# A change to a kernel

A Trainium2 kernel in Tile for eight cores. Each change is traced through the code before it is run; then its result is given, and at the end why.

## The reference

~~~python
import numpy as np
import jax
import jax.numpy as jnp
def _softmax(x, axis=-1):
    return jax.nn.softmax(x, axis=axis)
def _gelu(x):
    return jax.nn.gelu(x, approximate=True)
def _silu(x):
    return jax.nn.silu(x)
def _sigmoid(x):
    return jax.nn.sigmoid(x)
def _layernorm(x, axis=-1, eps=1e-05):
    m = jnp.mean(x, axis=axis, keepdims=True)
    v = jnp.var(x, axis=axis, keepdims=True)
    return (x - m) / jnp.sqrt(v + eps)
def _scatter_add(tgt, idx, src, axis=0):
    return tgt.at[idx].add(src)
def _segment_sum(src, seg, n):
    return jax.ops.segment_sum(src, seg, n)
kernel_name = 'mk_seq_postln_d1_jaxref_r8_2de4f1'
def setup_float32(seed: int=0):
    np.random.seed(seed)
    _w = jnp.asarray
    def _L0_attn_setup():
        import jax, jax.numpy as jnp
        import numpy as np
        B, S, D = (8, 512, 128)
        H, DK, DV, L = (8, 64, 64, 32)
        key = jax.random.key(0)
        ks = jax.random.split(key, 6)
        x = jax.random.normal(ks[0], (B, S, D), dtype=jnp.float32)
        sd = 1.0 / np.sqrt(D)
        Wq = jax.random.normal(ks[1], (D, H * DK), dtype=jnp.float32) * sd
        Wk = jax.random.normal(ks[2], (D, H * DK), dtype=jnp.float32) * sd
        Wv = jax.random.normal(ks[3], (D, H * DV), dtype=jnp.float32) * sd
        betas = jax.random.normal(ks[4], (1, H, 1, DV), dtype=jnp.float32)
        Wo = jax.random.normal(ks[5], (H * DV, D), dtype=jnp.float32) * (1.0 / np.sqrt(H * DV))
        return {'x': x, 'Wq': Wq, 'Wk': Wk, 'Wv': Wv, 'betas': betas, 'Wo': Wo}
    _L0_attn_in = _L0_attn_setup()
    def _L0_ffn_setup():
        import jax, jax.numpy as jnp
        import numpy as np
        B, S, H, F, E = (4, 256, 128, 512, 8)
        key = jax.random.key(0)
        ks = jax.random.split(key, 8)
        s = 1.0 / np.sqrt(H)
        sf = 1.0 / np.sqrt(F)
        return {'x': jax.random.normal(ks[0], (B, S, H), jnp.float32), 'wr': jax.random.uniform(ks[1], (H, E), jnp.float32, -s, s), 'br': jax.random.uniform(ks[2], (E,), jnp.float32, -s, s), 'w1': jax.random.uniform(ks[3], (E, H, F), jnp.float32, -s, s), 'b1': jax.random.uniform(ks[4], (E, F), jnp.float32, -s, s), 'w2': jax.random.uniform(ks[5], (E, F, H), jnp.float32, -sf, sf), 'b2': jax.random.uniform(ks[6], (E, H), jnp.float32, -sf, sf)}
    _L0_ffn_in = _L0_ffn_setup()
    _d = {'L0_attn_x': _L0_attn_in['x'], 'L0_attn_Wq': _L0_attn_in['Wq'], 'L0_attn_Wk': _L0_attn_in['Wk'], 'L0_attn_Wv': _L0_attn_in['Wv'], 'L0_attn_betas': _L0_attn_in['betas'], 'L0_attn_Wo': _L0_attn_in['Wo'], 'L0_ffn_wr': _L0_ffn_in['wr'], 'L0_ffn_br': _L0_ffn_in['br'], 'L0_ffn_w1': _L0_ffn_in['w1'], 'L0_ffn_b1': _L0_ffn_in['b1'], 'L0_ffn_w2': _L0_ffn_in['w2'], 'L0_ffn_b2': _L0_ffn_in['b2']}
    _x0 = _d['L0_attn_x']
    _d['L0_attn_x'] = jax.random.normal(jax.random.fold_in(jax.random.key(0), 1), (1, 2048, 128), dtype=_x0.dtype)
    del _x0
    return _d
def reference_float32(L0_attn_x, L0_attn_Wq, L0_attn_Wk, L0_attn_Wv, L0_attn_betas, L0_attn_Wo, L0_ffn_wr, L0_ffn_br, L0_ffn_w1, L0_ffn_b1, L0_ffn_w2, L0_ffn_b2):
    def _L0_attn_ref(x, Wq, Wk, Wv, betas, Wo):
        import jax, jax.numpy as jnp
        import numpy as np
        B, S, D = (8, 512, 128)
        H, DK, DV, L = (8, 64, 64, 32)
        b, s, d = x.shape
        n_seq = s // L
        xs = x.reshape(b, n_seq, L, d)
        def proj(W, dh):
            p = xs @ W
            return p.reshape(b, n_seq, L, H, dh).transpose(1, 0, 3, 2, 4)
        q = proj(Wq, DK)
        k = proj(Wk, DK)
        v = proj(Wv, DV)
        scale = 1.0 / np.sqrt(DK)
        gate = jax.nn.sigmoid(betas)
        mem0 = jnp.zeros((b, H, DK, DV), dtype=x.dtype)
        z0 = jnp.ones((b, H, DK, 1), dtype=x.dtype) / DK
        def step(carry, inp):
            mem, z = carry
            q_s, k_s, v_s = inp
            sq = jax.nn.elu(q_s) + 1.0
            att_mem = sq @ mem / (sq @ z)
            sk = jax.nn.elu(k_s) + 1.0
            mem = mem + jnp.einsum('bhlk,bhlv->bhkv', sk, v_s)
            z = z + sk.sum(axis=-2, keepdims=True).transpose(0, 1, 3, 2)
            att_dot = jax.nn.softmax(jnp.einsum('bhik,bhjk->bhij', q_s, k_s) * scale, axis=-1)
            att = att_dot @ v_s
            att = gate * att_mem + (1.0 - gate) * att
            return ((mem, z), att)
        _, outs = jax.lax.scan(step, (mem0, z0), (q, k, v))
        out = outs.transpose(1, 0, 3, 2, 4).reshape(b, s, H * DV)
        return out @ Wo
    def _L0_ffn_ref(x, wr, br, w1, b1, w2, b2):
        import jax, jax.numpy as jnp
        import numpy as np
        B, S, H, F, E = (4, 256, 128, 512, 8)
        scores = jnp.einsum('bsh,he->bse', x, wr) + br
        expert_id = jnp.argmax(scores, axis=-1)
        h = jnp.einsum('bsh,ehf->ebsf', x, w1) + b1[:, None, None, :]
        h = jax.nn.gelu(h, approximate=False)
        y = jnp.einsum('ebsf,efh->ebsh', h, w2) + b2[:, None, None, :]
        one_hot = jax.nn.one_hot(expert_id, E, dtype=x.dtype)
        out = jnp.einsum('ebsh,bse->bsh', y, one_hot)
        return out
    x = L0_attn_x
    x = _layernorm(x + _L0_attn_ref(x, L0_attn_Wq, L0_attn_Wk, L0_attn_Wv, L0_attn_betas, L0_attn_Wo), axis=-1)
    x = _layernorm(x + _L0_ffn_ref(x, L0_ffn_wr, L0_ffn_br, L0_ffn_w1, L0_ffn_b1, L0_ffn_w2, L0_ffn_b2), axis=-1)
    return x
_drawn_inputs = setup_float32
def setup_float32(seed=0):
    import zlib
    import numpy as np
    out = dict(_drawn_inputs(seed))
    spreads = {}
    factors = {'L0_ffn_b1': 3.144}
    for name, (base, spread) in spreads.items():
        noise = np.random.default_rng([zlib.crc32(name.encode()), seed]).standard_normal(out[name].shape)
        drawn = base * np.exp(spread * noise) if base else spread * noise
        out[name] = jnp.asarray(drawn.astype(out[name].dtype))
    for name, factor in factors.items():
        out[name] = (out[name] * factor).astype(out[name].dtype)
    return out
def setup_inputs():
    return {k: jnp.asarray(v).astype(jnp.bfloat16) for k, v in setup_float32(0).items()}
def reference(**inputs):
    out = reference_float32(**{k: v.astype(jnp.float32) for k, v in inputs.items()})
    return jax.tree.map(lambda v: v.astype(jnp.bfloat16), out)
~~~

## The kernel

This version passes the check below.

~~~python
import numpy as np
import ml_dtypes
import concourse.bass as bass
from concourse import mybir
BF = mybir.dt.bfloat16
F32 = mybir.dt.float32
U32 = mybir.dt.uint32
AF = mybir.ActivationFunctionType
ALU = mybir.AluOpType
AX = mybir.AxisListType
def input_shard_spec():
    return {"L0_attn_x": (None, ("core_a", "core_b", "hbm"), None)}
def _consts():
    p = np.arange(128)
    ident = np.eye(128, dtype=np.float32)
    cen = np.concatenate([ident - 1.0 / 128.0, np.zeros((128, 8), np.float32), np.full((128, 4), 1.0 / 128.0, np.float32)], axis=1)
    ktab = np.where(p[:, None, None] == p[None, None, :], np.arange(8, dtype=np.float32)[None, :, None], 99.0)
    ktab = np.broadcast_to(ktab, (128, 8, 128)).reshape(128, 1024)
    iota = np.broadcast_to(np.arange(128, dtype=np.float32)[None, :], (128, 128))
    z0 = np.zeros((128, 4, 65), np.float32)
    z0[:, :, 64] = 1.0 / 64.0
    win = np.zeros((128, 15, 128), np.float32)
    win[:, 8:] = ident[:, None, :]
    bf = ml_dtypes.bfloat16
    misc = np.concatenate([cen, z0.reshape(128, 260), iota], axis=1)
    return ident.astype(bf), misc.astype(bf), ktab.astype(bf), win.reshape(128, 1920).astype(bf)
def kernel(tc, ins, outs):
    nc = tc.nc
    x, out = ins["L0_attn_x"], outs[0]
    c_id, c_misc, c_k, c_win = _consts()
    d_id = nc.inline_tensor(c_id, name="cst_id")
    d_misc = nc.inline_tensor(c_misc, name="cst_misc")
    d_k = nc.inline_tensor(c_k, name="cst_k")
    d_win = nc.inline_tensor(c_win, name="cst_win")
    PE = nc.tensor
    V = nc.vector
    S = nc.scalar
    G = nc.gpsimd
    SY = nc.sync
    with tc.sbuf_pool(name="sb", bufs=1) as sb, tc.psum_pool(name="ps", bufs=1) as ps, tc.manual_schedule():
        PS = ps.tile([128, 4096], F32, offset=0, name="PS")
        def R(b, c0, n):
            return PS[:, b * 512 + c0:b * 512 + c0 + n]
        def RB(b, c0, n):
            return R(b, c0, n // 2).bitcast(BF)
        def R2(b, c0, n):
            return PS[:, b * 512:b * 512 + 1024].rearrange("p (r f) -> p r f", r=2)[:, :, c0:c0 + n]
        def T(shape, name, dt=BF):
            return sb.tile(shape, dt, name=name)
        def T2(shape, name, dt=BF):
            return [sb.tile(shape, dt, name=f"{name}{t}") for t in range(2)]
        xt = T([128, 2, 128], "xt")
        wq = T([128, 512], "wq")
        wk = T([128, 512], "wk")
        wv = T([128, 512], "wv")
        wo = T([128, 4, 128], "wo")
        bet = T([128, 4], "bet")
        wr = T([128, 8], "wr")
        brb = T([128, 8], "brb")
        w1 = T([128, 8, 512], "w1")
        w2 = T([128, 8, 512], "w2")
        b1p = T([128, 512], "b1p")
        b2p = T([128, 128], "b2p")
        idt = T([128, 128], "idt")
        misc = T([128, 528], "misc")
        ktab = T([128, 1024], "ktab")
        dg = T([128, 8, 128], "dg")
        ident = idt[:]
        cen = misc[:, 0:128]
        cmat = misc[:, 0:136]
        z0 = misc[:, 140:400]
        iota = misc[:, 400:528]
        SY.dma_start(out=xt[:], in_=x[0].rearrange("(t p) f -> p t f", p=128))
        S.dma_start(out=idt[:], in_=d_id[:, :])
        SY.dma_start(out=wk[:], in_=ins["L0_attn_Wk"][:, :])
        S.dma_start(out=wv[:], in_=ins["L0_attn_Wv"][:, :])
        SY.dma_start(out=wq[:], in_=ins["L0_attn_Wq"][:, :])
        SY.dma_start(out=bet[:], in_=ins["L0_attn_betas"][0, :, 0, :].rearrange("(c r) d -> (r d) c", r=2))
        SY.dma_start(out=wo[:], in_=ins["L0_attn_Wo"][:, :].rearrange("(c p) f -> p c f", p=128))
        SY.dma_start(out=wr[:], in_=ins["L0_ffn_wr"][:, :])
        SY.dma_start(out=misc[:], in_=d_misc[:, :])
        S.preload_act_table_set("natural_log_exp_and_others")
        inv = T([128, 128], "inv")
        zer = T([128, 260], "zer")
        vg = T2([128, 8, 65], "vg")
        V.memset(inv[:], 1.0 / 128.0)
        ones = T([128, 128], "ones")
        V.memset(ones[:], 1.0)
        V.memset(zer[:], 0.0)
        for t in range(2):
            V.memset(vg[t][:, :, 64:65], 1.0)
        pid = G.partition_id()
        G.dma_start(out=dg[:].rearrange("p a b -> p (a b)"), in_=d_win[:, bass.ds(pid * 128, 1024)])
        G.memset(b1p[:], 0.0)
        G.memset(b2p[:], 0.0)
        SY.dma_start(out=ktab[:], in_=d_k[:, :])
        SY.dma_start(out=brb[:], in_=ins["L0_ffn_br"][:].partition_broadcast(128))
        SY.dma_start(out=b1p[0:8, :], in_=ins["L0_ffn_b1"][:, :])
        SY.dma_start(out=b2p[0:8, :], in_=ins["L0_ffn_b2"][:, :])
        w1d = ins["L0_ffn_w1"][:, :, :].rearrange("e d f -> d e f")
        w2d = ins["L0_ffn_w2"][:, :, :].rearrange("e (p c) h -> p e (c h)", c=4)
        ones4 = ones[:].unsqueeze(1).to_broadcast([128, 4, 128])
        def fill(b, n):
            for _ in range(n):
                PE.matmul(R(b, 0, 512).rearrange("p (a f) -> p a f", a=4), inv[:], ones4, start=True, stop=True)
        def addone(b):
            PE.matmul(R(b, 0, 512).rearrange("p (a f) -> p a f", a=4), inv[:], ones4, start=True, stop=False, skip_group_check=True)
        TK = [slice(0, 128), slice(128, 256)]
        def f4(ap):
            return ap.rearrange("p (a f) -> p a f", a=4)
        fill(7, 3)
        addone(2)
        addone(3)
        for t in range(2):
            PE.transpose(RB(0, 64 * t, 128), xt[:, t, :], ident)
        xT = T([128, 256], "xT")
        V.tensor_copy(xT[:], RB(0, 0, 256))
        sk = T2([128, 512], "sk")
        ek = T2([128, 512], "ek")
        for t in range(2):
            PE.matmul(R(2 + t, 0, 512), xT[:, TK[t]], wk[:], start=False, stop=True, skip_group_check=True)
        for t in range(2):
            PE.matmul(R(4 + t, 0, 512), xT[:, TK[t]], wv[:], start=True, stop=True)
        def v3(t):
            return R(4 + t, 0, 512).rearrange("p (h d) -> p h d", h=8)
        for t in range(2):
            S.activation(ek[t][:], R(2 + t, 0, 512), AF.Exp, bias=-1.0)
            V.scalar_tensor_tensor(sk[t][:], ek[t][:], 1.0, R(2 + t, 0, 512), ALU.min, ALU.max)
        for t in range(2):
            S.activation(vg[t][:, :, 0:64], v3(t), AF.Copy)
        kT = T2([128, 4, 128], "kT")
        qT = T2([128, 4, 128], "qT")
        eq = T2([128, 4, 128], "eq")
        sqT = T2([128, 4, 128], "sqT")
        def proj_k(t):
            for pr in range(4):
                PE.matmul(R(1, pr * 128, 128), wk[:, pr * 128:pr * 128 + 128], xT[:, TK[t]], start=True, stop=True)
        def proj_q(t):
            addone(0)
            for pr in range(4):
                PE.matmul(R(0, pr * 128, 128), wq[:, pr * 128:pr * 128 + 128], xT[:, TK[t]], start=False, stop=(pr == 3), skip_group_check=True)
        def copy_k(t):
            S.activation(kT[t][:], f4(R(1, 0, 512)), AF.Copy)
        def copy_q(t):
            S.activation(qT[t][:], f4(R(0, 0, 512)), AF.Copy, bias=-1.0)
        def exp_q(t):
            S.activation(eq[t][:], f4(R(0, 0, 512)), AF.Exp, bias=-1.0)
        def sq(t):
            V.scalar_tensor_tensor(sqT[t][:], eq[t][:], 1.0, f4(R(0, 0, 512)), ALU.min, ALU.max)
        proj_k(0)
        proj_q(0)
        copy_k(0)
        copy_q(0)
        exp_q(0)
        gate = T([128, 4], "gate", F32)
        gat1 = T([128, 4], "gat1", F32)
        clo = T([128, 8], "clo")
        woT = T([128, 4, 128], "woT")
        wof = T([128, 4, 128], "wof", F32)
        wsm = T([128, 4, 9], "wsm", F32)
        ohf = T2([128, 8], "ohf", F32)
        woa = T2([128, 4, 136], "woa")
        wol = T2([128, 4, 8], "wol")
        def gates():
            S.activation(gate[:], bet[:], AF.Exp, scale=-1.0)
        def gates2():
            V.tensor_scalar(gate[:], gate[:], 1.0, None, ALU.add)
            V.reciprocal(gate[:], gate[:])
            V.tensor_scalar(gat1[:], gate[:], -1.0, 1.0, ALU.mult, ALU.add)
        def wo_tr():
            for c in range(4):
                PE.transpose(RB(7, 64 * c, 128), wo[:, c, :], ident)
            PE.matmul(R(6, 260, 8), cen, wr[:], start=True, stop=True)
        def wr_copy():
            V.tensor_copy(misc[:, 128:136], R(6, 260, 8))
            V.tensor_tensor(clo[:], R(6, 260, 8), misc[:, 128:136], ALU.subtract)
        def wo_copy():
            S.activation(woT[:], RB(7, 0, 512).rearrange("p (a f) -> p a f", a=4), AF.Copy)
        def wo_mul():
            for c in range(4):
                o = R(6, 272 + c * 16, 9)
                PE.matmul(o, woT[:, c, :], misc[:, 128:137], start=True, stop=False, skip_group_check=True)
                PE.matmul(o[:, 0:8], woT[:, c, :], clo[:], start=False, stop=True, skip_group_check=True)
        def wo_f():
            S.activation(wsm[:], R(6, 272, 64).rearrange("p (a f) -> p a f", a=4)[:, :, 0:9], AF.Copy)
        def wo_gate():
            G.tensor_tensor(wof[:], wo[:], wsm[:, :, 8:9].to_broadcast([128, 4, 128]), ALU.subtract)
            for k, gt in ((1, gat1), (0, gate)):
                gr = T([128, 4, 8], f"gr{k}", F32)
                G.tensor_tensor(woa[k][:, :, 0:128], wof[:], gt[:].unsqueeze(2).to_broadcast([128, 4, 128]), ALU.mult)
                G.tensor_tensor(gr[:], wsm[:, :, 0:8], gt[:].unsqueeze(2).to_broadcast([128, 4, 8]), ALU.mult)
                G.tensor_copy(woa[k][:, :, 128:136], gr[:])
                G.tensor_tensor(wol[k][:], gr[:], woa[k][:, :, 128:136], ALU.subtract)
        def hs(h):
            return slice(64 * (h % 2), 64 * (h % 2) + 64)
        def tot():
            for h in range(8):
                f = 65 * (h // 2)
                for t in range(2):
                    PE.matmul(R(6, f, 65)[hs(h), :], sk[t][:, h * 64:h * 64 + 64], vg[t][:, h, :], start=(t == 0), stop=(t == 1))
        def tot0():
            for h in range(8):
                PE.matmul(R(7, 65 * (h // 2), 65)[hs(h), :], sk[0][:, h * 64:h * 64 + 64], vg[0][:, h, :], start=True, stop=True)
        tb = T([128, 260], "tb")
        t0b = T([128, 4, 65], "t0b")
        every = T([128, 8, 260], "every")
        fin = T2([128, 128], "fin")
        allo = T2([128, 8, 128], "allo")
        def scores(t):
            for pr in range(4):
                for s in range(4):
                    for par in range(2):
                        r = slice(64 * par, 64 * par + 64)
                        q0 = slice(32 * s, 32 * s + 32)
                        PE.matmul(R(4 + par, 128 * t + 32 * pr, 32)[q0, :], qT[t][r, pr, q0], kT[t][r, pr, q0], start=True, stop=True)
        stb = T2([128, 4, 3, 65], "stb")
        sbk = (2, 0)
        def states(t):
            for s in (3, 2, 1):
                for h in range(8):
                    pr = h // 2
                    PE.matmul(R(sbk[t] + pr // 2, 195 * (pr % 2) + 65 * (s - 1), 65)[hs(h), :], sk[t][0:32 * s, h * 64:h * 64 + 64], vg[t][0:32 * s, h, :], start=True, stop=True)
        def copy_states(t, half, e):
            o = stb[t][:, 2 * half:2 * half + 2].rearrange("p a s f -> p (a s f)")
            i = R(sbk[t] + half, 0, 390)
            if e == "A":
                S.activation(o, i, AF.Copy)
            else:
                V.tensor_copy(o, i)
        mx = T2([128, 2, 4], "mx", F32)
        sd = T2([128, 2, 4, 32], "sd", F32)
        P = T2([128, 2, 4, 32], "P")
        Pn = T2([128, 2, 4, 32], "Pn")
        PT = T2([128, 2, 4, 32], "PT")
        sm = T2([128, 2, 4], "sm", F32)
        def sm_max(t):
            v = R2(4, 128 * t, 128).rearrange("p r (a k) -> p r a k", a=4)
            V.tensor_reduce(mx[t][:], v, AX.X, ALU.max)
            V.tensor_tensor(sd[t][:], v, mx[t][:].unsqueeze(3).to_broadcast([128, 2, 4, 32]), ALU.subtract)
        def sm_exp(t):
            S.activation(P[t][:], sd[t][:], AF.Exp, scale=0.125)
        def sm_sum(t):
            V.tensor_reduce(sm[t][:], P[t][:], AX.X, ALU.add)
            V.reciprocal(sm[t][:], sm[t][:])
        def sm_mul(t, e):
            e.tensor_tensor(Pn[t][:], P[t][:], sm[t][:].unsqueeze(3).to_broadcast([128, 2, 4, 32]), ALU.mult)
        def sm_tr(t):
            V.transpose(PT[t][:].rearrange("p r a k -> p (r a k)"), Pn[t][:].rearrange("p r a k -> p (r a k)"))
        asT = T2([128, 4, 4, 32], "asT")
        def seg_att(t):
            for h in range(8):
                for s in range(4):
                    r = slice(32 * s, 32 * s + 32)
                    PE.matmul(R(4 + s, 384 + 32 * (h // 2), 32)[hs(h), :], vg[t][r, h, 0:64], PT[t][r, h % 2, h // 2, :], start=True, stop=True)
        def copy_as(t):
            for half in range(2):
                i = PS[:, (4 + 2 * half) * 512:(6 + 2 * half) * 512].rearrange("p (s f) -> p s f", s=2)[:, :, 384:512].rearrange("p s (c q) -> p s c q", c=4)
                S.activation(asT[t][:, :, 2 * half:2 * half + 2].rearrange("p c s q -> p s c q"), i, AF.Copy)
        nbk = (2, 4)
        def nv(t, par, c0=0, n=260):
            return R(nbk[t] + par, c0, n)
        def mem_local(t):
            for par in range(2):
                r = slice(64 * par, 64 * par + 64)
                if t == 0:
                    PE.matmul(nv(t, par), sqT[t][r, 0, :], zer[r, :], start=True, stop=False, skip_group_check=True)
                else:
                    for pr in range(4):
                        PE.matmul(nv(t, par, 65 * pr, 65), sqT[t][r, pr, :], t0b[r, pr, :], start=(pr == 0), stop=False, skip_group_check=True)
            for pr in range(4):
                for s in (1, 2, 3):
                    for par in range(2):
                        r = slice(64 * par, 64 * par + 64)
                        q0 = slice(32 * s, 32 * s + 32)
                        PE.matmul(nv(t, par, 65 * pr, 65)[q0, :], sqT[t][r, pr, q0], stb[t][r, pr, s - 1, :], start=False, stop=False, skip_group_check=True)
        mp = T([128, 4, 65], "mp")
        def prior():
            PE.matmul(R(6, 0, 260), ident, z0, start=True, stop=False)
            for r8 in range(8):
                PE.matmul(R(6, 0, 260), dg[:, 7 - r8, :], every[:, r8, :], start=False, stop=(r8 == 7))
        def mem_prior(t):
            for pr in range(4):
                for par in range(2):
                    r = slice(64 * par, 64 * par + 64)
                    PE.matmul(nv(t, par, 65 * pr, 65), sqT[t][r, pr, :], mp[r, pr, :], start=False, stop=(pr == 3), skip_group_check=True)
        att = T2([128, 4, 2, 64], "att")
        rm = T2([128, 2, 4], "rm", F32)
        am = T2([128, 4, 128], "am")
        jk = T2([128, 128], "jk")
        var = T2([128, 1], "var", F32)
        rstd = T2([128, 1], "rstd", F32)
        lg = T2([128, 8], "lg", F32)
        x1 = T2([128, 128], "x1")
        m8 = T2([128, 8], "m8", F32)
        i8 = T2([128, 8], "i8", U32)
        fi = T2([128, 1], "fi", F32)
        D = T2([128, 1024], "D")
        oh = T2([128, 128], "oh")
        ohT = T2([128, 128], "ohT")
        xm = T2([128, 8, 128], "xm")
        def att_norm(t):
            v = R2(nbk[t], 0, 260).rearrange("p r (a k) -> p r a k", a=4)
            V.reciprocal(rm[t][:], v[:, :, :, 64])
            V.tensor_tensor(att[t][:].rearrange("p a r d -> p r a d"), v[:, :, :, 0:64], rm[t][:].unsqueeze(3).to_broadcast([128, 2, 4, 64]), ALU.mult)
        def rp(t):
            return R(7, 136 * t, 136)
        def proj_early(t):
            r = rp(t)
            PE.matmul(r, xT[:, TK[t]], cmat, start=True, stop=False, skip_group_check=True)
            PE.matmul(r[:, 128:136], xT[:, TK[t]], clo[:], start=False, stop=False, skip_group_check=True)
            for c in range(4):
                a = asT[t][:, c].rearrange("p s q -> p (s q)")
                PE.matmul(r, a, woa[1][:, c, :], start=False, stop=False, skip_group_check=True)
                PE.matmul(r[:, 128:136], a, wol[1][:, c, :], start=False, stop=False, skip_group_check=True)
        def att_tr(t):
            for c in range(4):
                PE.transpose(RB(6, 64 * c, 128), att[t][:, c].rearrange("p b d -> p (b d)"), ident)
        def copy_am(t):
            S.activation(am[t][:, 0:2], RB(6, 0, 256).rearrange("p (a f) -> p a f", a=2), AF.Copy)
            V.tensor_copy(am[t][:, 2:4], RB(6, 128, 256).rearrange("p (a f) -> p a f", a=2))
        def proj_late(t):
            for c in range(4):
                PE.matmul(rp(t), am[t][:, c, :], woa[0][:, c, :], start=False, stop=False, skip_group_check=True)
                PE.matmul(rp(t)[:, 128:136], am[t][:, c, :], wol[0][:, c, :], start=False, stop=(c == 3), skip_group_check=True)
        def norm1(t):
            S.activation(jk[t][:], rp(t)[:, 0:128], AF.Square, scale=float(128 ** -0.5), accum_out=var[t][:])
            S.activation(var[t][:], var[t][:], AF.Ln, bias=1e-5)
            S.activation(rstd[t][:], var[t][:], AF.Exp, scale=-0.5)
            S.activation(x1[t][:], rp(t)[:, 0:128], AF.Copy, scale=rstd[t][:])
        def rd_lg(t):
            V.scalar_tensor_tensor(lg[t][:], rp(t)[:, 128:136], rstd[t][:, 0:1], brb[:], ALU.mult, ALU.add)
        def rd_max(t):
            V.max(m8[t][:], lg[t][:])
        def rd_idx(t):
            V.max_index(i8[t][:], m8[t][:], lg[t][:])
        def rd_fi(t):
            V.tensor_copy(fi[t][:], i8[t][:, 0:1])
        def rd_D(t, i):
            V.tensor_scalar(D[t][:, 512 * i:512 * i + 512], ktab[:, 512 * i:512 * i + 512], fi[t][:, 0:1], None, ALU.is_equal)
        def rd_oh(t):
            V.tensor_scalar(oh[t][:], iota, fi[t][:, 0:1], None, ALU.is_equal)
            V.tensor_scalar(ohf[t][:], iota[:, 0:8], fi[t][:, 0:1], None, ALU.is_equal)
        xbk = (2, 0)
        def route_mm(t):
            for i in range(2):
                PE.matmul(R(xbk[t] + i, 0, 512), x1[t][:], D[t][:, 512 * i:512 * i + 512], start=True, stop=True)
            PE.matmul(R(7, 272, 128), oh[t][:], ident, start=True, stop=True)
        def copy_xm(t, i, e):
            o, p = xm[t][:, 4 * i:4 * i + 4, :], f4(R(xbk[t] + i, 0, 512))
            if e == "A":
                S.activation(o, p, AF.Copy)
            else:
                V.tensor_copy(o, p)
        def copy_oh(t):
            V.tensor_copy(ohT[t][:], R(7, 272, 128))
        w1v = w1[:].rearrange("p e (f c) -> p e c f", c=4)
        b1v = b1p[:].rearrange("p (f c) -> p c f", c=4)
        w2v = w2[:].rearrange("p e (c h) -> p e c h", c=4)
        g = T2([128, 4, 128], "g")
        hbk = (4, 6)
        def up(t, i):
            for k in range(2):
                fc = 2 * i + k
                o = R(hbk[t] + i, 128 * k, 128)
                for e in range(8):
                    PE.matmul(o, w1v[:, e, fc, :], xm[t][:, e, :], start=(e == 0), stop=False)
                PE.matmul(o, b1v[:, fc, :], ohT[t][:], start=False, stop=True)
        def gelu(t, i):
            S.activation(g[t][:, 2 * i:2 * i + 2, :], R(hbk[t] + i, 0, 256).rearrange("p (a f) -> p a f", a=2), AF.Gelu)
        ym = T2([128, 8, 128], "ym")
        ybk = (2, 0)
        def rs(t):
            return R(4 + t, 0, 128)
        def res(t):
            PE.matmul(rs(t), ident, x1[t][:], start=True, stop=False, skip_group_check=True)
            PE.matmul(rs(t), ohT[t][:], b2p[:], start=False, stop=False, skip_group_check=True)
        def down(t, e0, n):
            b, c = ybk[t] + e0 // 4, 128 * (e0 % 4)
            for fc in range(4):
                PE.matmul(R(b, c, 128 * n), g[t][:, fc, :], w2v[:, e0:e0 + n, fc, :], start=(fc == 0), stop=(fc == 3))
        def mask_v(t, e0, n):
            b, c = ybk[t] + e0 // 4, 128 * (e0 % 4)
            V.tensor_tensor(ym[t][:, e0:e0 + n, :], R(b, c, 128 * n).rearrange("p (a f) -> p a f", a=n), oh[t][:, e0:e0 + n].unsqueeze(2).to_broadcast([128, n, 128]), ALU.mult)
        def mask_s(t, e):
            S.activation(ym[t][:, e, :], R(ybk[t] + e // 4, 128 * (e % 4), 128), AF.Copy, scale=ohf[t][:, e:e + 1])
        def esum(t, e0, n):
            for k in range(e0, e0 + n):
                PE.matmul(rs(t), ident, ym[t][:, k, :], start=False, stop=(k == 7), skip_group_check=True)
        st6 = T2([128, 6], "st6", F32)
        mv = T2([128, 2], "mv", F32)
        lv = T2([128, 1], "lv", F32)
        r2 = T2([128, 1], "r2", F32)
        def norm2(t):
            V.bn_stats(st6[t][:], rs(t))
            V.bn_aggr(mv[t][:], st6[t][:])
            S.activation(lv[t][:], mv[t][:, 1:2], AF.Ln, bias=1e-5)
            S.activation(r2[t][:], lv[t][:], AF.Exp, scale=-0.5)
            V.tensor_scalar(fin[t][:], rs(t), mv[t][:, 0:1], r2[t][:, 0:1], ALU.subtract, ALU.mult)
        with tc.collective(replica_groups=[list(range(8))], shared_outs=[every[:], allo[0][:], allo[1][:]], sems=3) as cc:
            def gather(t):
                inc = cc.remote_dma_broadcast_einops(allo[t][:], fin[t][:], remote_sem=cc.sems[1 + t], repeat="R p f -> S p R f")
                cc.wait_inc(cc.sems[1 + t], inc, acquire=[allo[t][:]])
            def store(t):
                SY.dma_start(out=out[0].rearrange("(r u p) f -> p u r f", r=8, u=2, p=128)[:, t], in_=allo[t][:])
            wo_tr()
            gates()
            tot()
            tbi = V.tensor_copy(tb[:], R(6, 0, 260))
            inc = cc.remote_dma_broadcast_einops(every[:], tb[:], remote_sem=cc.sems[0], repeat="R p f -> S p R f")
            cc.wait_inc(cc.sems[0], inc, acquire=[every[:]])
            for di in (SY.dma_start(out=w1[:, 0:4], in_=w1d[:, 0:4]),
                       SY.dma_start(out=w1[:, 4:8], in_=w1d[:, 4:8]),
                       SY.dma_start(out=w2[:, 0:4], in_=w2d[:, 0:4]),
                       SY.dma_start(out=w2[:, 4:8], in_=w2d[:, 4:8])):
                tc.add_manual_dep(di.ins, tbi.ins.name, mybir.DependencyInfo(mybir.DependencyClass.Sync, mybir.DependencyReason.DATA), reason="after exchange")
            proj_k(1)
            scores(0)
            states(0)
            wo_copy()
            sm_max(0)
            wr_copy()
            copy_states(0, 0, "A")
            sm_exp(0)
            tot0()
            wo_mul()
            copy_states(0, 1, "A")
            sq(0)
            copy_k(1)
            sm_sum(0)
            gates2()
            proj_q(1)
            wo_f()
            wo_gate()
            sm_mul(0, V)
            copy_q(1)
            fill(1, 2)
            sm_tr(0)
            exp_q(1)
            mem_local(0)
            scores(1)
            sm_max(1)
            prior()
            S.activation(t0b[:], f4(R(7, 0, 260)), AF.Copy)
            seg_att(0)
            sm_exp(1)
            sq(1)
            V.tensor_copy(mp[:].rearrange("p a f -> p (a f)"), R(6, 0, 260))
            states(1)
            copy_as(0)
            mem_prior(0)
            sm_sum(1)
            copy_states(1, 0, "A")
            copy_states(1, 1, "A")
            att_norm(0)
            sm_mul(1, G)
            mem_local(1)
            proj_early(0)
            att_tr(0)
            copy_am(0)
            sm_tr(1)
            mem_prior(1)
            proj_late(0)
            seg_att(1)
            att_norm(1)
            norm1(0)
            fill(3, 2)
            rd_lg(0)
            rd_max(0)
            rd_idx(0)
            rd_fi(0)
            att_tr(1)
            copy_as(1)
            copy_am(1)
            rd_D(0, 0)
            rd_D(0, 1)
            rd_oh(0)
            proj_early(1)
            proj_late(1)
            route_mm(0)
            norm1(1)
            copy_xm(0, 0, "A")
            copy_xm(0, 1, "V")
            copy_oh(0)
            rd_lg(1)
            rd_max(1)
            rd_idx(1)
            rd_fi(1)
            rd_D(1, 0)
            rd_D(1, 1)
            rd_oh(1)
            S.preload_act_table_set("gelu_and_others")
            fill(0, 1)
            up(0, 0)
            gelu(0, 0)
            route_mm(1)
            copy_xm(1, 0, "A")
            copy_xm(1, 1, "V")
            copy_oh(1)
            up(0, 1)
            gelu(0, 1)
            up(1, 0)
            gelu(1, 0)
            up(1, 1)
            gelu(1, 1)
            S.preload_act_table_set("natural_log_exp_and_others")
            res(0)
            res(1)
            down(0, 0, 4)
            mask_v(0, 0, 4)
            down(0, 4, 4)
            mask_v(0, 4, 4)
            esum(0, 0, 4)
            down(1, 0, 4)
            mask_v(1, 0, 4)
            esum(0, 4, 4)
            norm2(0)
            gather(0)
            down(1, 4, 2)
            mask_v(1, 4, 2)
            esum(1, 0, 4)
            down(1, 6, 2)
            mask_v(1, 6, 1)
            mask_s(1, 7)
            esum(1, 4, 4)
            norm2(1)
            gather(1)
            store(0)
            store(1)
~~~

## The check

Each version is built for the chip and then run in the instruction-level simulator with its race detector on. The run must end, and the outputs must be finite and agree with the reference within bounds. A version can fail by a data race, a semaphore race, a deadlock, NaN or inf, wrong values, a read of memory that it has not written, or a refusal by the build. The simulator fills memory that was never written with NaN and refuses most reads of bytes that still belong to an earlier tile. Tile gives a tile its slot at its first write; tiles of one tag take their slots in the order in which the code first writes them, while other ready work may be reordered; a deadlock over slots is found when the kernel is built. The race detector takes semaphore waits and drains, with what follows from them, as order. Queue order serves between TensorE's matmuls and transposes, except in the row-tile case below; on another engine it does not order a compute instruction's write after an earlier compute instruction's read, whatever the distance. It also counts as data races, when nothing orders them, two engines on one PSUM bank and 32-partition quadrant, reads included; two matmuls from different row tiles of one tiling mode into one bank and quadrant; and two Pool instructions in which different Q7 cores both read or both write the same 16 partitions, the cores being counted from each operand's start partition. A wait on an engine's compute instruction covers its earlier compute instructions. Most reads of SBUF or PSUM bytes last written under another tensor's name are refused, padding included.

## Change 1, to the kernel above

~~~diff
--- before.py
+++ after.py
@@ -152,27 +152,36 @@
         copy_k(0)
         copy_q(0)
         exp_q(0)
-        gate = T([128, 4], "gate", F32)
-        gat1 = T([128, 4], "gat1", F32)
+        gt2 = T([128, 2, 4], "gt2", F32)
+        gate = gt2[:, 0]
+        gat1 = gt2[:, 1]
         clo = T([128, 8], "clo")
         woT = T([128, 4, 128], "woT")
         wof = T([128, 4, 128], "wof", F32)
         wsm = T([128, 4, 9], "wsm", F32)
         ohf = T2([128, 8], "ohf", F32)
-        woa = T2([128, 4, 136], "woa")
-        wol = T2([128, 4, 8], "wol")
+        woat = T([128, 2, 4, 136], "woat")
+        wolt = T([128, 2, 4, 8], "wolt")
+        grt = T([128, 2, 4, 8], "grt", F32)
+        woa = [woat[:, 0], woat[:, 1]]
+        wol = [wolt[:, 0], wolt[:, 1]]
         def gates():
-            S.activation(gate[:], bet[:], AF.Exp, scale=-1.0)
-        def gates2():
-            V.tensor_scalar(gate[:], gate[:], 1.0, None, ALU.add)
-            V.reciprocal(gate[:], gate[:])
-            V.tensor_scalar(gat1[:], gate[:], -1.0, 1.0, ALU.mult, ALU.add)
+            S.activation(gate, bet[:], AF.Exp, scale=-1.0)
+        def gates2(i):
+            if i == 0:
+                V.tensor_scalar(gate, gate, 1.0, None, ALU.add)
+            elif i == 1:
+                V.reciprocal(gate, gate)
+            else:
+                V.tensor_scalar(gat1, gate, -1.0, 1.0, ALU.mult, ALU.add)
         def wo_tr():
             for c in range(4):
                 PE.transpose(RB(7, 64 * c, 128), wo[:, c, :], ident)
+        def wr_mm():
             PE.matmul(R(6, 260, 8), cen, wr[:], start=True, stop=True)
-        def wr_copy():
+        def wr_hi():
             V.tensor_copy(misc[:, 128:136], R(6, 260, 8))
+        def wr_lo():
             V.tensor_tensor(clo[:], R(6, 260, 8), misc[:, 128:136], ALU.subtract)
         def wo_copy():
             S.activation(woT[:], RB(7, 0, 512).rearrange("p (a f) -> p a f", a=4), AF.Copy)
@@ -185,12 +194,12 @@
             S.activation(wsm[:], R(6, 272, 64).rearrange("p (a f) -> p a f", a=4)[:, :, 0:9], AF.Copy)
         def wo_gate():
             G.tensor_tensor(wof[:], wo[:], wsm[:, :, 8:9].to_broadcast([128, 4, 128]), ALU.subtract)
-            for k, gt in ((1, gat1), (0, gate)):
-                gr = T([128, 4, 8], f"gr{k}", F32)
-                G.tensor_tensor(woa[k][:, :, 0:128], wof[:], gt[:].unsqueeze(2).to_broadcast([128, 4, 128]), ALU.mult)
-                G.tensor_tensor(gr[:], wsm[:, :, 0:8], gt[:].unsqueeze(2).to_broadcast([128, 4, 8]), ALU.mult)
-                G.tensor_copy(woa[k][:, :, 128:136], gr[:])
-                G.tensor_tensor(wol[k][:], gr[:], woa[k][:, :, 128:136], ALU.subtract)
+            G.tensor_tensor(woa[1][:, :, 0:128], wof[:], gat1.unsqueeze(2).to_broadcast([128, 4, 128]), ALU.mult)
+            for k in range(2):
+                G.tensor_tensor(grt[:, k], wsm[:, :, 0:8], gt2[:, k].unsqueeze(2).to_broadcast([128, 4, 8]), ALU.mult)
+            G.tensor_copy(woat[:, :, :, 128:136], grt[:])
+            G.tensor_tensor(wolt[:], grt[:], woat[:, :, :, 128:136], ALU.subtract)
+            G.tensor_tensor(woa[0][:, :, 0:128], wof[:], gate.unsqueeze(2).to_broadcast([128, 4, 128]), ALU.mult)
         def hs(h):
             return slice(64 * (h % 2), 64 * (h % 2) + 64)
         def tot():
@@ -236,11 +245,14 @@
         def sm_max(t):
             v = R2(4, 128 * t, 128).rearrange("p r (a k) -> p r a k", a=4)
             V.tensor_reduce(mx[t][:], v, AX.X, ALU.max)
+        def sm_sub(t):
+            v = R2(4, 128 * t, 128).rearrange("p r (a k) -> p r a k", a=4)
             V.tensor_tensor(sd[t][:], v, mx[t][:].unsqueeze(3).to_broadcast([128, 2, 4, 32]), ALU.subtract)
         def sm_exp(t):
             S.activation(P[t][:], sd[t][:], AF.Exp, scale=0.125)
         def sm_sum(t):
             V.tensor_reduce(sm[t][:], P[t][:], AX.X, ALU.add)
+        def sm_rec(t):
             V.reciprocal(sm[t][:], sm[t][:])
         def sm_mul(t, e):
             e.tensor_tensor(Pn[t][:], P[t][:], sm[t][:].unsqueeze(3).to_broadcast([128, 2, 4, 32]), ALU.mult)
@@ -252,8 +264,8 @@
                 for s in range(4):
                     r = slice(32 * s, 32 * s + 32)
                     PE.matmul(R(4 + s, 384 + 32 * (h // 2), 32)[hs(h), :], vg[t][r, h, 0:64], PT[t][r, h % 2, h // 2, :], start=True, stop=True)
-        def copy_as(t):
-            for half in range(2):
+        def copy_as(t, halves=(0, 1)):
+            for half in halves:
                 i = PS[:, (4 + 2 * half) * 512:(6 + 2 * half) * 512].rearrange("p (s f) -> p s f", s=2)[:, :, 384:512].rearrange("p s (c q) -> p s c q", c=4)
                 S.activation(asT[t][:, :, 2 * half:2 * half + 2].rearrange("p c s q -> p s c q"), i, AF.Copy)
         nbk = (2, 4)
@@ -298,9 +310,11 @@
         oh = T2([128, 128], "oh")
         ohT = T2([128, 128], "ohT")
         xm = T2([128, 8, 128], "xm")
-        def att_norm(t):
+        def att_rec(t):
             v = R2(nbk[t], 0, 260).rearrange("p r (a k) -> p r a k", a=4)
             V.reciprocal(rm[t][:], v[:, :, :, 64])
+        def att_mul(t):
+            v = R2(nbk[t], 0, 260).rearrange("p r (a k) -> p r a k", a=4)
             V.tensor_tensor(att[t][:].rearrange("p a r d -> p r a d"), v[:, :, :, 0:64], rm[t][:].unsqueeze(3).to_broadcast([128, 2, 4, 64]), ALU.mult)
         def rp(t):
             return R(7, 136 * t, 136)
@@ -315,17 +329,22 @@
         def att_tr(t):
             for c in range(4):
                 PE.transpose(RB(6, 64 * c, 128), att[t][:, c].rearrange("p b d -> p (b d)"), ident)
-        def copy_am(t):
-            S.activation(am[t][:, 0:2], RB(6, 0, 256).rearrange("p (a f) -> p a f", a=2), AF.Copy)
-            V.tensor_copy(am[t][:, 2:4], RB(6, 128, 256).rearrange("p (a f) -> p a f", a=2))
+        def copy_am(t, i, e):
+            o, p = am[t][:, 2 * i:2 * i + 2], RB(6, 128 * i, 256).rearrange("p (a f) -> p a f", a=2)
+            if e == "A":
+                S.activation(o, p, AF.Copy)
+            else:
+                V.tensor_copy(o, p)
         def proj_late(t):
             for c in range(4):
                 PE.matmul(rp(t), am[t][:, c, :], woa[0][:, c, :], start=False, stop=False, skip_group_check=True)
                 PE.matmul(rp(t)[:, 128:136], am[t][:, c, :], wol[0][:, c, :], start=False, stop=(c == 3), skip_group_check=True)
-        def norm1(t):
+        def n1_sq(t):
             S.activation(jk[t][:], rp(t)[:, 0:128], AF.Square, scale=float(128 ** -0.5), accum_out=var[t][:])
+        def n1_rs(t):
             S.activation(var[t][:], var[t][:], AF.Ln, bias=1e-5)
             S.activation(rstd[t][:], var[t][:], AF.Exp, scale=-0.5)
+        def n1_x(t):
             S.activation(x1[t][:], rp(t)[:, 0:128], AF.Copy, scale=rstd[t][:])
         def rd_lg(t):
             V.scalar_tensor_tensor(lg[t][:], rp(t)[:, 128:136], rstd[t][:, 0:1], brb[:], ALU.mult, ALU.add)
@@ -341,9 +360,9 @@
             V.tensor_scalar(oh[t][:], iota, fi[t][:, 0:1], None, ALU.is_equal)
             V.tensor_scalar(ohf[t][:], iota[:, 0:8], fi[t][:, 0:1], None, ALU.is_equal)
         xbk = (2, 0)
-        def route_mm(t):
-            for i in range(2):
-                PE.matmul(R(xbk[t] + i, 0, 512), x1[t][:], D[t][:, 512 * i:512 * i + 512], start=True, stop=True)
+        def route_mm(t, i):
+            PE.matmul(R(xbk[t] + i, 0, 512), x1[t][:], D[t][:, 512 * i:512 * i + 512], start=True, stop=True)
+        def route_oh(t):
             PE.matmul(R(7, 272, 128), oh[t][:], ident, start=True, stop=True)
         def copy_xm(t, i, e):
             o, p = xm[t][:, 4 * i:4 * i + 4, :], f4(R(xbk[t] + i, 0, 512))
@@ -374,15 +393,19 @@
         def res(t):
             PE.matmul(rs(t), ident, x1[t][:], start=True, stop=False, skip_group_check=True)
             PE.matmul(rs(t), ohT[t][:], b2p[:], start=False, stop=False, skip_group_check=True)
+        def yloc(t, e):
+            if t == 1 and e >= 6:
+                return 6, 128 * (e - 6)
+            return ybk[t] + e // 4, 128 * (e % 4)
         def down(t, e0, n):
-            b, c = ybk[t] + e0 // 4, 128 * (e0 % 4)
+            b, c = yloc(t, e0)
             for fc in range(4):
                 PE.matmul(R(b, c, 128 * n), g[t][:, fc, :], w2v[:, e0:e0 + n, fc, :], start=(fc == 0), stop=(fc == 3))
         def mask_v(t, e0, n):
-            b, c = ybk[t] + e0 // 4, 128 * (e0 % 4)
+            b, c = yloc(t, e0)
             V.tensor_tensor(ym[t][:, e0:e0 + n, :], R(b, c, 128 * n).rearrange("p (a f) -> p a f", a=n), oh[t][:, e0:e0 + n].unsqueeze(2).to_broadcast([128, n, 128]), ALU.mult)
         def mask_s(t, e):
-            S.activation(ym[t][:, e, :], R(ybk[t] + e // 4, 128 * (e % 4), 128), AF.Copy, scale=ohf[t][:, e:e + 1])
+            S.activation(ym[t][:, e, :], R(*yloc(t, e), 128), AF.Copy, scale=ohf[t][:, e:e + 1])
         def esum(t, e0, n):
             for k in range(e0, e0 + n):
                 PE.matmul(rs(t), ident, ym[t][:, k, :], start=False, stop=(k == 7), skip_group_check=True)
@@ -390,11 +413,13 @@
         mv = T2([128, 2], "mv", F32)
         lv = T2([128, 1], "lv", F32)
         r2 = T2([128, 1], "r2", F32)
-        def norm2(t):
+        def n2_st(t):
             V.bn_stats(st6[t][:], rs(t))
             V.bn_aggr(mv[t][:], st6[t][:])
+        def n2_rs(t):
             S.activation(lv[t][:], mv[t][:, 1:2], AF.Ln, bias=1e-5)
             S.activation(r2[t][:], lv[t][:], AF.Exp, scale=-0.5)
+        def n2_out(t):
             V.tensor_scalar(fin[t][:], rs(t), mv[t][:, 0:1], r2[t][:, 0:1], ALU.subtract, ALU.mult)
         with tc.collective(replica_groups=[list(range(8))], shared_outs=[every[:], allo[0][:], allo[1][:]], sems=3) as cc:
             def gather(t):
@@ -413,87 +438,105 @@
                        SY.dma_start(out=w2[:, 0:4], in_=w2d[:, 0:4]),
                        SY.dma_start(out=w2[:, 4:8], in_=w2d[:, 4:8])):
                 tc.add_manual_dep(di.ins, tbi.ins.name, mybir.DependencyInfo(mybir.DependencyClass.Sync, mybir.DependencyReason.DATA), reason="after exchange")
+            wr_mm()
             proj_k(1)
             scores(0)
+            sm_max(0)
+            wr_hi()
+            gates2(0)
             states(0)
             wo_copy()
-            sm_max(0)
-            wr_copy()
+            sm_sub(0)
+            wr_lo()
+            gates2(1)
             copy_states(0, 0, "A")
+            tot0()
             sm_exp(0)
-            tot0()
+            sq(0)
             wo_mul()
             copy_states(0, 1, "A")
-            sq(0)
+            gates2(2)
+            sm_sum(0)
+            wo_f()
             copy_k(1)
-            sm_sum(0)
-            gates2()
+            wo_gate()
             proj_q(1)
-            wo_f()
-            wo_gate()
+            sm_rec(0)
             sm_mul(0, V)
             copy_q(1)
-            fill(1, 2)
+            prior()
+            exp_q(1)
             sm_tr(0)
-            exp_q(1)
-            mem_local(0)
             scores(1)
             sm_max(1)
-            prior()
             S.activation(t0b[:], f4(R(7, 0, 260)), AF.Copy)
+            mem_local(0)
+            sm_sub(1)
             seg_att(0)
+            V.tensor_copy(mp[:].rearrange("p a f -> p (a f)"), R(6, 0, 260))
             sm_exp(1)
             sq(1)
-            V.tensor_copy(mp[:].rearrange("p a f -> p (a f)"), R(6, 0, 260))
+            mem_prior(0)
+            copy_as(0)
+            att_rec(0)
+            sm_sum(1)
             states(1)
-            copy_as(0)
-            mem_prior(0)
-            sm_sum(1)
+            att_mul(0)
+            sm_rec(1)
+            proj_early(0)
+            sm_mul(1, G)
             copy_states(1, 0, "A")
             copy_states(1, 1, "A")
-            att_norm(0)
-            sm_mul(1, G)
+            att_tr(0)
+            copy_am(0, 0, "A")
+            copy_am(0, 1, "V")
+            sm_tr(1)
             mem_local(1)
-            proj_early(0)
-            att_tr(0)
-            copy_am(0)
-            sm_tr(1)
+            proj_late(0)
+            n1_sq(0)
             mem_prior(1)
-            proj_late(0)
             seg_att(1)
-            att_norm(1)
-            norm1(0)
-            fill(3, 2)
+            n1_rs(0)
+            att_rec(1)
             rd_lg(0)
+            n1_x(0)
+            att_mul(1)
+            copy_as(1)
             rd_max(0)
             rd_idx(0)
             rd_fi(0)
+            fill(3, 2)
             att_tr(1)
-            copy_as(1)
-            copy_am(1)
             rd_D(0, 0)
+            copy_am(1, 0, "A")
+            copy_am(1, 1, "A")
+            proj_early(1)
             rd_D(0, 1)
+            route_mm(0, 0)
             rd_oh(0)
-            proj_early(1)
-            proj_late(1)
-            route_mm(0)
-            norm1(1)
+            route_mm(0, 1)
+            route_oh(0)
             copy_xm(0, 0, "A")
             copy_xm(0, 1, "V")
+            proj_late(1)
             copy_oh(0)
+            n1_sq(1)
+            n1_rs(1)
+            up(0, 0)
             rd_lg(1)
+            n1_x(1)
             rd_max(1)
             rd_idx(1)
             rd_fi(1)
+            S.preload_act_table_set("gelu_and_others")
             rd_D(1, 0)
             rd_D(1, 1)
             rd_oh(1)
-            S.preload_act_table_set("gelu_and_others")
-            fill(0, 1)
-            up(0, 0)
+            route_mm(1, 0)
+            route_mm(1, 1)
+            route_oh(1)
+            copy_xm(1, 0, "V")
             gelu(0, 0)
-            route_mm(1)
-            copy_xm(1, 0, "A")
             copy_xm(1, 1, "V")
             copy_oh(1)
             up(0, 1)
@@ -511,18 +554,22 @@
             mask_v(0, 4, 4)
             esum(0, 0, 4)
             down(1, 0, 4)
+            esum(0, 4, 4)
+            n2_st(0)
+            n2_rs(0)
             mask_v(1, 0, 4)
-            esum(0, 4, 4)
-            norm2(0)
+            down(1, 4, 2)
+            n2_out(0)
             gather(0)
-            down(1, 4, 2)
             mask_v(1, 4, 2)
             esum(1, 0, 4)
             down(1, 6, 2)
             mask_v(1, 6, 1)
             mask_s(1, 7)
             esum(1, 4, 4)
-            norm2(1)
+            n2_st(1)
+            n2_rs(1)
+            n2_out(1)
             gather(1)
             store(0)
             store(1)
~~~

### Trace

1. The hunks in diff order.
   - Gate hunk: `gate`, `gat1`, `woa`, `wol`, `gr` become slices of joint tiles `gt2`, `woat`, `wolt`, `grt`. `gates2` splits in three, `wr_mm` leaves `wo_tr`, and `wr_copy` splits into `wr_hi` and `wr_lo`.
   - `wo_gate`: Pool order changes, and one copy and one subtract cover both k.
   - `sm_max`/`sm_sub` and `sm_sum`/`sm_rec` are split, and `copy_as` takes halves.
   - `att_norm`, `copy_am`, `norm1` and `norm2` are split.
   - `route_mm` is split into `route_mm(t, i)` (banks 2, 3 or 0, 1) and `route_oh(t)` (bank 7, columns 272..399).
   - `yloc`: for t=1, experts 6 and 7 move from bank 1 to bank 6.
   - The schedule: a new order throughout, with `fill(1, 2)` and `fill(0, 1)` gone.

2. Joint tiles. Does each slice have a writer before its reader? `gates()` writes gt2[:,0], `gates2(0)` and `gates2(1)` update it, and `gates2(2)` writes gt2[:,1]; all precede `wo_gate()`. `grt[:, k]` is written for k=0 and 1 before `G.tensor_copy(woat[:, :, :, 128:136], grt[:])`. That output has steps 544, 136, 1 over [2,4,8], three free dims inside one partition row. Every operand is SBUF, as Pool requires, and starts at partition 0, so each Q7 core keeps its own 16 partitions. woat columns 0:128 and 128:136 are both written before `proj_early(0)` and `proj_late(0)`. This closes.

3. `wr_mm` now follows `tot()`. Bank 6 columns 0..259 hold the totals, and `tb` reads them before `wr_mm` in the code. `wr_mm` starts at column 260 and is a single start/stop matmul, so it clears bits but leaves the data of 0..259. `wr_hi` and `wr_lo` read 260..267 before `wo_mul` uses `misc[:, 128:137]` and `clo`. Tile orders two engines on one bank. This closes.

4. Bank 7 early on. `wo_tr` fills words 0..255, `wo_copy` reads them, then `tot0` overwrites 0..259 and `t0b` reads that before `seg_att(0)` (columns 384..511) and `proj_early(0)`. The order holds.

5. `prior()` moved up, ahead of `scores(1)`. Could PE block on `every` before its own broadcast? The broadcast depends on `tb`, which depends on `tot()`, both earlier; no core's send needs anything after `prior()`. Bank 6 columns 272.. were read by `wo_f` before. The group of nine matmuls is contiguous on PE; `seg_att(0)` then clears bank 6 bits but not data, and `mp` reads 0..259 correctly. No cycle appears.

6. Banks 0 to 3. `sq(0)` reads bank 0 before `addone(0)` of `proj_q(1)`. `copy_q(1)`, `exp_q(1)`, `sq(1)` and `copy_k(1)` precede `states(1)`, which writes banks 0 and 1. `copy_states(0, ·)` precedes `mem_local(0)` in banks 2 and 3. From `mem_local(0)` to `mem_prior(0)` the only starting matmuls are `seg_att(0)` in banks 4..7, so the bits in 2 and 3 survive.

7. Banks 4 and 5. `copy_as(0)` precedes `mem_local(1)`. Between that and `mem_prior(1)` comes only `proj_late(0)` in bank 7. `seg_att(1)`, whose start flags clear halves of banks 4..7, comes after `mem_prior(1)`, so data remains for `att_rec(1)` and `att_mul(1)`. `up(0, 0)` in bank 4 follows those reads and `copy_as(1)`.

8. `yloc`: down(1,6,2) writes bank 6 columns 0..255. `gelu(1, 0)` has read the same columns, and Tile keeps that order. `mask_v(1, 6, 1)` and `mask_s(1, 7)` use the same `yloc`: columns 0 and 128. `down(1, 4, 2)` stays in bank 1, columns 0..255. This closes.

9. The open group of t=0 in bank 7. `rp(0)` is columns 0..135. `proj_early(0)` opens with start=True; until `proj_late(0)` come `att_tr(0)` in bank 6 and `mem_local(1)` in 4 and 5. No start lands in bank 7, so `proj_late(0)` adds to bits that are set. `seg_att(1)`'s s=3 matmuls come afterwards, and `n1_x(0)` reads only data.

10. The open group of t=1 in bank 7. `rp(1)` is columns 136..271. The new order reads `proj_early(1)`, `rd_D(0, 1)`, `route_mm(0, 0)`, `rd_oh(0)`, `route_mm(0, 1)`, `route_oh(0)`, `copy_xm(0, 0, "A")`, `copy_xm(0, 1, "V")`, `proj_late(1)`. `proj_early(1)` starts the group with `cmat` and adds the four `woa[1]` terms, all with stop=False. Does anything start in bank 7 before `proj_late(1)`? `route_mm` goes to banks 2 and 3. But `route_oh(0)` is `PE.matmul(R(7, 272, 128), oh[t][:], ident, start=True, stop=True)`: bank 7, M=128, hence all four quadrants. Its columns 272..399 are disjoint from 136..271, but disjoint columns do not help: the Trainium skill's PSUM page states that a matmul with `first_mm` clears the has_written bits over the whole 2 KiB bank in the quadrants written, leaving the data.

11. The consequence, with the first trips of `proj_late(1)`. At c=0, `PE.matmul(rp(t), am[t][:, c, :], woa[0][:, c, :], start=False, ...)` finds the bits of 136..271 clear, so it overwrites and sets them. The matmul with `wol[0]` and the trips c=1, 2, 3 then add. The result is only the gated memory term; the centred residual `xT @ cmat`, the `clo` correction and the four local attention terms are lost. Previously `proj_late(1)` stood before `route_mm(0)`, so the group was closed when that start came. PE order is fixed by the code, so this occurs on every schedule.

12. Is there an earlier failure from this? Both accesses are PE with full rows, so queue order serves and there is no race. The opening matmul carries `skip_group_check=True`; the printed lines do not show a builder refusal of `route_oh`. `n1_sq(1)` sums squares of a nonzero finite tensor, and `bias=1e-5` keeps Ln finite, so there is no NaN.

13. Remaining places. `copy_oh(0)` reads 272..399, which `proj_late(1)` does not touch. `route_oh(1)` follows `n1_x(1)` and `rd_lg(1)`, with no group open. The gelu table is loaded after `n1_x(1)`, and the copies after it run on V. `n2_*` keep their order.

14. Weighing. The one certain fault is the clearing of bank 7's bits between `proj_early(1)` and `proj_late(1)`. The second token tile loses its residual and local attention, which shifts routing logits and x1 and thus the second half of every core's rows. The forecast is finite but wrong output.

Verdict before the run: it gives wrong values (chance of passing: 3 in 100).

### Result

The version gave wrong values.

~~~text
AssertionError: relative error 9.886040e-01 > 2e-2
assert 0.9886040404836892 < 0.02
~~~

## Trying a fix

Steps 10 and 11 already found it: `route_oh(0)` starts in bank 7 while `rp(1)` is open. The relative error 9.886040e-01 against 2e-2 fits a wrong second token tile. `route_oh(0)` can follow `proj_late(1)`; moving it alone keeps both `route_mm(0, i)` early.

~~~diff
--- before.py
+++ after.py
@@ -516,8 +516,8 @@
             rd_oh(0)
             route_mm(0, 1)
-            route_oh(0)
             copy_xm(0, 0, "A")
             copy_xm(0, 1, "V")
             proj_late(1)
+            route_oh(0)
             copy_oh(0)
             n1_sq(1)
~~~

With the move, no start lands in bank 7 between `proj_early(1)` and `proj_late(1)`, so the late terms add to the residual and local terms. The later start of `route_oh(0)` clears only bits; `n1_sq(1)`, `rd_lg(1)` and `n1_x(1)` read kept data. `copy_oh(0)` still follows its writer, and no tile or space is added. The open groups in the other banks hold by the same count. A small risk is a second numeric fault hidden by the large error. Chance of passing: 94 in 100.

The patched version passed the check.

The run confirms that the order of `route_oh(0)` and `proj_late(1)` was the fault, and shows no second fault; the patched version was not run on a chip. The patch cures it: no start flag falls inside the open group. It gives up only the place of `route_oh(0)` ahead of `proj_late(1)`; `copy_oh(0)` follows both, as it did before the patch. The split of `route_mm` and both early `route_mm(0, i)` calls stay.

## Why change 1 failed

The rule is on the Trainium skill's PSUM page: a matmul with `first_mm` clears the has_written bits, not the data, of its whole 2 KiB bank in the quadrants it writes, and a later matmul without it overwrites where the bit is clear.

Before the change, `proj_late(1)` stood ahead of `route_mm(0)`, so the group was finished. A chip would compute the same wrong sums, with no error raised (not run).

The trace in hindsight. The forecast was right, and by the real cause. Step 10 decided it: it listed the instructions between `proj_early(1)` and `proj_late(1)`, found the start flag of `route_oh(0)` in bank 7, and did not let disjoint columns close the question. Step 11 followed the bits through the trips of `proj_late(1)`.

The result settles the doubt of step 12: the build accepted the kernel and the check stopped at the relative error. The patched version keeps every other part of the change, and its pass agrees with the closings in steps 2 to 9 and with step 13. Step 12 rests partly on an unseen check, and says so.

To carry over. When a reordering puts matmuls between the two parts of an accumulation group, list every `start=True` matmul and every transpose in that interval by bank and quadrant; disjoint columns do not protect the open group on trn2.
